# A change to a kernel

A Trainium2 kernel in raw Bass. Each change is traced through the code before it is run; then its result is given, and at the end why.

## The inputs

From the reference program:

~~~python
kernel_name = 'mk_conv_seq_d4_conv_nchw512_24daa1'
~~~

The reference program's inputs, by name, type and shape:

~~~text
x: float32 [2, 512, 32, 32]
L0_conv_bn1_g: float32 [512]
L0_conv_bn1_b: float32 [512]
L0_conv_bn2_g: float32 [512]
L0_conv_bn2_b: float32 [512]
L0_conv_qw: float32 [8, 64, 64]
L0_conv_kw: float32 [8, 64, 64]
L0_conv_vw: float32 [8, 64, 64]
L0_conv_out_w: float32 [512, 512]
L0_conv_out_b: float32 [512]
L0_conv_off_dw_w: float32 [64, 1, 6, 6]
L0_conv_off_dw_b: float32 [64]
L0_conv_off_pw_w: float32 [2, 64]
L0_conv_cpb_w1: float32 [2, 128]
L0_conv_cpb_b1: float32 [128]
L0_conv_cpb_w2: float32 [128, 128]
L0_conv_cpb_b2: float32 [128]
L0_conv_cpb_w3: float32 [128, 1]
L0_conv_cpb_b3: float32 [1]
L0_conv_mlp_w1: float32 [2048, 512]
L0_conv_mlp_b1: float32 [2048]
L0_conv_mlp_w2: float32 [512, 2048]
L0_conv_mlp_b2: float32 [512]
L1_conv_dw_w: float32 [256, 1, 3, 3]
L1_conv_dw_b: float32 [256]
L1_conv_pw_w: float32 [512, 256, 1, 1]
L1_conv_pw_b: float32 [512]
L1_conv_off_w: float32 [18, 512, 3, 3]
L1_conv_off_b: float32 [18]
L1_conv_dc_w: float32 [512, 512, 3, 3]
L1_conv_dc_b: float32 [512]
L1_conv_ln_g: float32 [512]
L1_conv_ln_b: float32 [512]
L1_conv_a_dw_w: float32 [256, 1, 3, 3]
L1_conv_a_dw_b: float32 [256]
L1_conv_a_pw_w: float32 [512, 256, 1, 1]
L1_conv_a_pw_b: float32 [512]
L2_conv_wq: float32 [64, 512]
L2_conv_bq: float32 [64]
L2_conv_wk: float32 [64, 512]
L2_conv_bk: float32 [64]
L2_conv_wv: float32 [512, 512]
L2_conv_bv: float32 [512]
L2_conv_gamma: float32 [1]
L3_conv_gn_scale: float32 [512]
L3_conv_gn_bias: float32 [512]
L3_conv_W_qkv: float32 [512, 1536]
L3_conv_b_qkv: float32 [1536]
L3_conv_W_out: float32 [512, 512]
L3_conv_b_out: float32 [512]
~~~

## The kernel

This version passes the check below. Parts that the changes do not touch are left out, as marked.

~~~python
from contextlib import ExitStack
import math
import numpy as np
import concourse.bass as bass
from concourse import mybir
F32 = mybir.dt.float32
F32R = mybir.dt.float32r
BF16 = mybir.dt.bfloat16
I32 = mybir.dt.int32
U32 = mybir.dt.uint32
ALU = mybir.AluOpType
ACT = mybir.ActivationFunctionType
AX = mybir.AxisListType
P = 128
B, C, H, W = 2, 512, 32, 32
HW = H * W
TOK = B * HW
CT = C // P
NF = 512
NT = TOK // NF
GROUPS, DH = 8, 64
PAIRS = CT * B
NJ = 64
HID = 4 * C
class Scope:
    used = []
    def __init__(self, nc, stack, tag):
        self.nc, self.stack, self.tag = nc, stack, tag
    def sb(self, name, shape, dt=F32, side=None):
        return self.stack.enter_context(self.nc.sbuf_tensor(f"{self.tag}_{name}", shape, dt, side=side))
    def ps(self, name, shape):
        return self.stack.enter_context(self.nc.psum_tensor(f"{self.tag}_{name}", shape, F32))
    def sem(self, name):
        sem = self.stack.enter_context(self.nc.semaphore(f"{self.tag}_{name}"))
        self.used.append(sem)
        return sem
    def block(self):
        return self.stack.enter_context(self.nc.Block())
def clear_semaphores(nc):
    with nc.Block() as block:
        @block.gpsimd
        def _(pool):
            for sem in Scope.used:
                pool.sem_clear(sem)
    Scope.used.clear()
def layer0_sampling(nc, d, g):
    with ExitStack() as stack:
        s = Scope(nc, stack, "smp")
        Q, KBD, VBD, POS, PX, W1P = g["Q"], g["KBD"], g["VBD"], g["POS"], g["POSX"], g["W1P"]
        vec, ident = g["vec"], g["ident"]
        V = g["V"]
        XN = g["X"]
        QW = s.sb("qw", [P, CT, P])
        KW = s.sb("kw", [P, CT, P])
        VW = s.sb("vw", [P, CT, DH])
        PR = H + 4
        QP = s.sb("qpad", [P, PAIRS * PR + 4, W + 2])
        s1 = s.sb("s1", [P, CT])
        OFF = s.sb("off", [P, PAIRS * 9, 8])
        PWB = s.sb("pwb", [P, 2, 2, P])
        GP = s.sb("gpix", [P, 2, PAIRS * 2 * NJ])
        TH = GP[:].rearrange("p a (r h j) -> p a r h j", r=PAIRS, h=2)
        VG = s.sb("vgrid", [P, 2, PAIRS * 2 * NJ])
        OFG = VG[:, 0, 0:PAIRS * NJ]
# ... lines 65 to 77 stand in the diff
                                                        s.sem("pwb_ready"), s.sem("off_mm"), s.sem("tanh_done"))
        grid, hx_a, hx_ready, hy_a, hy_ready, sm_ready = (s.sem("grid"), s.sem("hx_a"), s.sem("hx_ready"),
                                                          s.sem("hy_a"), s.sem("hy_ready"), s.sem("sm_ready"))
        xt_mm, xt_ready = s.sem("xt_mm"), s.sem("xt_ready")
        kv_mm, kv_ready, k_mm, kbd_ready, v_mm, vbd_ready = (s.sem("kv_mm"), s.sem("kv_ready"), s.sem("k_mm"),
                                                             s.sem("kbd_ready"), s.sem("v_mm"), s.sem("vbd_ready"))
        qflat = QP[:].rearrange("p h w -> p (h w)")
        U = [qflat[:, i * P * 32:(i + 1) * P * 32].rearrange("p (g q) -> p g q", q=32) for i in range(2)]
        NTM = qflat[:, 2 * P * 32:2 * P * 32 + P * 8].rearrange("p (g e) -> p g e", e=8)
        REST = qflat[:, 2 * P * 32 + P * 8:2 * P * 32 + P * 13].rearrange("p (k m) -> p k m", m=P)
        NTB, W1R, W1S = REST[:, 0, :], REST[:, 1:3, :], REST[:, 3:5, :]
        UB = s.sb("ub", [P, P, 32], BF16)
        W1F = s.sb("w1f", [P, P])
        W1B = s.sb("w1b", [P, 3, P], BF16)
        pos_step, pos_abs, pos_ln, pos_sgn, w1_step = (s.sem("pos_step"), s.sem("pos_abs"), s.sem("pos_ln"),
                                                       s.sem("pos_sgn"), s.sem("w1_step"))
        block = s.block()
        NQ = CT * NT
        @block.sync
# ... lines 97 to 129 stand in the diff
                    i = t * NT + n
                    if i >= 4:
                        pe.wait_ge(q_ready, i - 3)
# ... lines 133 to 138 stand in the diff
                if i >= 2:
                    pe.wait_ge(xt_ready, i - 1)
                for k in range(4):
                    col = b * HW + (half * 4 + k) * P
                    mm = pe.transpose(pt[:, i % 2, k, :], XN[:, t, col:col + P], ident[:])
                mm.then_inc(xt_mm, 1)
            pe.wait_ge(gelu_done, 1)
            pe.wait_ge(pwb_ready, 4)
            pe.wait_ge(q_ready, NQ)
            for xy in range(2):
                for gh in range(2):
# ... lines 150 to 165 stand in the diff
            mm.then_inc(k_mm, 1)
            for pr in range(PAIRS):
                for gh in range(2):
                    r = slice(gh * DH, gh * DH + DH)
                    mm = pe.matmul(pt[r, pr % 2, pr // 2, 0:DH] if gh == 0 else pq[r, pr % 2, pr // 2 * DH:pr // 2 * DH + DH],
                                   KV[r, pr, :], VW[r, pr // B, :], start=True, stop=True)
# ... lines 172 to 177 stand in the diff
                act.copy(Q[:, t, n * NF:(n + 1) * NF], pq[:, i % 4, :]).then_inc(q_ready, 1)
            for i in range(PAIRS * 2):
# ... lines 180 to 186 stand in the diff
            for xy in range(2):
                for gh in range(2):
                    act.wait_ge(off_mm, xy * 2 + gh + 1)
                    act.activation(TH[:, xy, :, gh, :], pq[:, xy * 2 + gh, :].rearrange("p (a j) -> p a j", j=NJ),
                                   ACT.Tanh).then_inc(tanh_done, 1)
            act.wait_ge(grid, 7)
            act.activation(HX[:], GP[:, 0, :], ACT.Abs, bias=V("neg_px")).then_inc(hx_a, 1)
# ... lines 194 to 200 stand in the diff
                    act.activation(U[1], U[1], ACT.Ln, bias=1.0).then_inc(pos_ln, 1)
                    act.activation(U[0], U[0], ACT.Sign).then_inc(pos_sgn, 1)
                if c >= 2:
                    act.wait_ge(sm_ready, c - 1)
                act.activation(HYA[:, c % 2, :], GP[:, 1, :], ACT.Abs, bias=V("neg_py", c)).then_inc(hy_a, 1)
                act.wait_ge(hy_a, c + 1)
                act.activation(HYA[:, c % 2, :], HYA[:, c % 2, :], ACT.Relu, bias=1.0, scale=-1.0
                               ).then_inc(hy_ready, 1)
        @block.vector
        def _(v):
# ... lines 211 to 236 stand in the diff
                    else:
# ... lines 238 to 244 stand in the diff
                src = src[:, :] if part == 0 else src
                v.tensor_copy(W1B[:, part, :], src).then_inc(w1_step, 1)
                n += 1
                v.wait_ge(w1_step, n)
                if part < 2:
                    v.tensor_tensor(W1R[:, part, :], src, W1B[:, part, :], ALU.subtract).then_inc(w1_step, 1)
                    n += 1
                    v.wait_ge(w1_step, n)
            v.tensor_scalar(W1S[:, 0, :], W1B[:, 0, :], V("w_part", 0), None, ALU.mult).then_inc(w1_step, 1)
            n += 1
            for part in (1, 2):
                v.wait_ge(w1_step, n)
                v.scalar_tensor_tensor(W1S[:, part % 2, :], W1B[:, part, :], V("w_part", part), W1S[:, 1 - part % 2, :],
# ... lines 258 to 263 left out
            jg = vec[:, V.at["j_grid"]:V.at["j_grid"] + 2 * NJ].rearrange("p (a j) -> p a j", a=2)
            for xy in range(2):
                th = TH[:, xy].rearrange("p a g j -> p (a g) j")
                v.scalar_tensor_tensor(VG[:, xy, :].rearrange("p (a j) -> p a j", j=NJ), th, 4.0,
                                       jg[:, xy, :].unsqueeze(1).broadcast_to([P, 2 * PAIRS, NJ]),
# ... lines 269 to 281 left out
                                   ).then_inc(pos_step, 1)
            v.wait_ge(pos_step, 2)
            v.tensor_tensor(NTM, VG[:, 0, :].rearrange("p (g e) -> p g e", e=8),
                            vec[:, V.at["j_mask"]:V.at["j_mask"] + 8].unsqueeze(1).broadcast_to([P, P, 8]),
                            ALU.mult).then_inc(pos_step, 1)
            v.wait_ge(pos_step, 3)
            v.tensor_reduce(NTB, NTM, AX.X, ALU.add).then_inc(pos_step, 1)
            v.wait_ge(pos_step, 4)
# ... lines 290 to 295 stand in the diff
            n = 6
            for part in range(3):
# ... lines 298 to 303 stand in the diff
                else:
                    v.scalar_tensor_tensor(POS[:], UB[:], V("u_part", part), POS[:], ALU.mult, ALU.add).then_inc(pos_step, 1)
                n += 1
                if part < 2:
                    v.tensor_tensor(U[0], U[0], UB[:], ALU.subtract).then_inc(pos_step, 1)
                    n += 1
            v.wait_ge(pos_step, n)
# ... lines 311 to 316 stand in the diff
            for gh in range(2):
                r = slice(gh * DH, gh * DH + DH)
                v.tensor_scalar(KBD[r, :, gh * NJ:(gh + 1) * NJ], po[r, :].rearrange("p (a j) -> p a j", j=NJ),
                                DH ** -0.5, None, ALU.mult).then_inc(kbd_ready, 1)
            v.wait_ge(v_mm, 1)
            for gh in range(2):
                r = slice(gh * DH, gh * DH + DH)
                for par in range(2):
                    src = pt[r, par, :, 0:DH] if gh == 0 else pq[r, par, 0:4 * DH].rearrange("p (a o) -> p a o", o=DH)
                    v.tensor_copy(VBD[r, par:PAIRS:2, gh * DH:(gh + 1) * DH], src).then_inc(vbd_ready, 1)
def layer0_bias(nc, d, g):
    with ExitStack() as stack:
        s = Scope(nc, stack, "cpb")
        POS, POSX, W1P, V = g["POS"], g["POSX"], g["W1P"], g["V"]
        KPI = 16
        ITERS = GROUPS * B * NJ // KPI
# ... lines 333 to 345 left out
        w_in, split, win_zero, win_ready = s.sem("w_in"), s.sem("split"), s.sem("win_zero"), s.sem("win_ready")
# ... lines 347 to 362 left out
        def quad_of(quad):
            c, half = divmod(quad, 2)
            return half, c // 2, c % 2, c
        def spread(eng, group, slot):
            eng.tensor_tensor(EXP[:, slot].rearrange("p (y x) -> p y x", x=W),
                              POSX[:, group, :].broadcast_to([P, H, W]),
                              POS[:, group, :].rearrange("p o y -> p y o").broadcast_to([P, H, W]),
# ... lines 370 to 372 left out
        def _(sp):
# ... lines 374 to 378 left out
            sp.dma_start(W2F[:], d["cpb_w2"]).then_inc(w_in, 16)
# ... lines 380 to 384 left out
            store(slice(ITERS, ITERS + 1))
# ... lines 386 to 388 left out
        def _(pool):
            for slot in range(2):
                spread(pool, slice(slot, slot + 1), slot)
# ... lines 392 to 402 left out
        def _(pe):
            def layer1(quad):
                half, slot, j, _ = quad_of(quad)
                for r in range(4):
                    rows = slice(32 * r, 32 * r + 32)
                    mm = pe.matmul(z1[:, r, :], W1P[rows, j, :], EXP[rows, slot, half * NF:(half + 1) * NF],
# ... lines 409 to 486 left out
        def _(v):
# ... lines 488 to 495 left out
            v.wait_ge(w_in, 16)
# ... lines 497 to 518 left out
def layer0_attention(nc, d, g):
    with ExitStack() as stack:
        s = Scope(nc, stack, "att")
        Q, KBD, VBD, AO, ident = g["Q"], g["KBD"], g["VBD"], g["AO"], g["ident"]
        NC = HW // P
        qf, af = Q[:].rearrange("p t n -> p (t n)"), AO[:].rearrange("p t n -> p (t n)")
        BS = s.sb("bs", [P, 3, HW])
        E = s.sb("e", [P, 3, NC * 2, NJ])
# ... lines 527 to 538 left out
        def _(sp):
            for a in range(PAIRS):
# ... lines 541 to 546 left out
            for u in range(3):
                sp.wait_ge(bias_in[u], 16 * len(range(u, PAIRS, 3)))
        @block.tensor
        def _(pe):
            def products(a):
# ... lines 552 to 554 left out
                for c in range(NC):
                    pe.matmul(ps[:, a % 2, c, :], qf[:, a * HW + c * P:a * HW + (c + 1) * P], KBD[:, a, :],
                              start=True, stop=False)
                    mm = pe.matmul(ps[:, a % 2, c, :], BS[:, a % 3, c * P:(c + 1) * P], ident[:], start=False, stop=True)
                mm.then_inc(sim_mm, 1)
            def turn(a):
# ... lines 561 to 563 left out
                for c in range(NC):
                    mm = pe.transpose(pa[:, c, :], E[:, a % 3, 2 * c:2 * c + 2, :].rearrange("p h j -> p (h j)"), ident[:])
                    if c % 4 == 3:
                        mm.then_inc(at_mm, 1)
            def values(a):
                for n in range(2):
# ... lines 570 to 572 left out
                    pe.matmul(pv[:, n, :], VBD[:, a, :], AT[:, a % 2, n * NF:(n + 1) * NF], start=True, stop=True
# ... lines 574 to 576 left out
            for a in range(PAIRS):
                if a + 2 < PAIRS:
# ... lines 579 to 582 left out
            values(PAIRS - 1)
        @block.vector
        def _(v):
            def shift(a):
                u = a % 2
                sim = ps[:, u].rearrange("p c (h j) -> p (c h) j", j=NJ)
# ... lines 589 to 593 left out
                v.tensor_tensor(E[:, a % 3], sim, MX[:, u, :].unsqueeze(2).broadcast_to([P, NC * 2, NJ]), ALU.subtract
                                ).then_inc(shifted, 1)
            def divide(a):
# ... lines 597 to 602 left out
                v.tensor_tensor(E[:, a % 3], E[:, a % 3], SU[:, u, :].unsqueeze(2).broadcast_to([P, NC * 2, NJ]), ALU.mult
# ... lines 604 to 606 left out
            for a in range(PAIRS):
                divide(a)
                if a + 2 < PAIRS:
                    shift(a + 2)
        @block.scalar
        def _(act):
# ... lines 613 to 620 left out
            for a in range(PAIRS):
                if a + 1 < PAIRS:
# ... lines 623 to 631 left out
            outputs(PAIRS - 1)
def layer0_mlp(nc, d, g):
    with ExitStack() as stack:
        s = Scope(nc, stack, "mlp")
        X, AO, WO, W1, W2, V = g["X"], g["AO"], g["WO"], g["W1"], g["W2"], g["V"]
# ... lines 637 to 645 left out
        py = s.ps("py", [P, CT, NF])
# ... lines 647 to 665 left out
        def _(pe):
            def three(out, i, cols, xa, xb, first, last):
# ... lines 668 to 670 left out
                return pe.matmul(out, a, xb, start=False, stop=last)
# ... lines 672 to 674 left out
            with pe.Fori(0, NT) as n:
# ... lines 676 to 678 left out
                def second(m):
# ... lines 680 to 683 left out
                    for o in range(CT):
                        if m == 0:
                            pe.wait_ge(y_ready, n * CT + o + 1)
                        mm = three(py[:, o, :], i, slice(o * P, (o + 1) * P), HA[:, m % 2, :], HB[:, m % 2, :],
                                   m == 0, m == HT - 1)
                    mm.then_inc(h_free, 1)
                for m in range(CT):
                    pe.wait_ge(hid_ready, n * HT + m + 1)
                    for k in range(CT):
# ... lines 693 to 696 left out
                        mm = three(ph[:, m, :], k, slice(m * P, (m + 1) * P), AA[:, k, :], AB[:, k, :], k == 0, k == CT - 1)
                    mm.then_inc(proj_mm, 1)
                for m in range(HT):
# ... lines 700 to 705 left out
                    for k in range(CT):
# ... lines 707 to 709 left out
                        mm = three(ph[:, m % 4, :], i, slice(k * P, (k + 1) * P), XA[:, k, :], XB[:, k, :],
# ... lines 711 to 716 left out
        def _(act):
            act.sem_inc(hid_ready, 4)
            with act.Fori(0, NT) as n:
# ... lines 720 to 753 left out
        def _(pool):
            with pool.Fori(0, NT) as n:
# ... lines 756 to 759 left out
        def _(v):
# ... lines 761 to 764 left out
            with v.Fori(0, NT) as n:
# ... lines 766 to 796 left out
def layer1(nc, d, g):
    with ExitStack() as stack:
        s = Scope(nc, stack, "dc")
        X, GATE, V, ident, WX = g["X"], g["GATE"], g["V"], g["ident"], g["X_AS_WEIGHTS"]
        HP = H + 4
        TAPS, K2 = 9, 2
        CHUNKS = HW // P
        S = NT * TAPS * 4
        SLOTS, GR, YR = 3, 4, 4
        def early(*tiles):
            with ExitStack() as room:
                t = Scope(nc, room, "dc")
                return [t.sb(*tile) for tile in tiles]
        PW, junk = early(("pw", [P, K2, C]), ("junk", [P, HW]))
        DH = s.sb("dh", [P, CT, TOK], F32R)
# ... lines 812 to 816 left out
        XP, OFW, DG, APW = early(("xp", [P, K2 * B, H + 2, W + 2]), ("ofw", [P, CT, TAPS, 32]), ("dg", [P, TAPS, P]),
# ... lines 818 to 823 left out
        ST = s.sb("st", [P, CT, NT, 6])
# ... lines 825 to 827 left out
        OT = s.sb("ot", [P, NT, 18, 4])
        A = {n: s.sb(n, [P, S]) for n in ("py", "px", "fy", "fx", "gy", "gx")}
# ... lines 830 to 835 left out
        LM, LR, LN = (s.sb("lm", [P, NT, 4, 2]), s.sb("lr", [P, NT, 4]), s.sb("ln", [P, NT, 4]))
        py = s.ps("py4", [P, CT, NF])
        pn = s.ps("pn", [P, CT, NF])
        po, pg, pt = pn[:, 0, :], pn[:, 1, :], pn[:, 2, :]
        x_spill = nc.dram_tensor("x_spill", (P, CT * TOK), F32).ap()
        table = [[nc.dram_tensor(f"conv_out{u}{b}", (HP * HP, C), F32).ap() for b in range(B)] for u in range(SLOTS)]
# ... lines 842 to 845 left out
        in_a, w_in, grid_in, dcb_in = s.sem("in_a"), s.sem("w_in"), s.sem("grid_in"), s.sem("dcb_in")
        spilled, wr_in = s.sem("spilled"), s.sem("wr_in")
        zeroed, xp_ready, dw_step = s.sem("zeroed"), s.sem("xp_ready"), s.sem("dw_step")
        edged, dg_ready, dw_mm, dw_ready, one_ready = (s.sem("edged"), s.sem("dg_ready"), s.sem("dw_mm"), s.sem("dw_ready"),
# ... lines 850 to 862 left out
        part, sampled = s.sem("part"), s.sem("sampled")
# ... lines 864 to 869 left out
        LAST = [(PLACE[TAPS - 1, n // 2]) * CHUNKS + (n % 2) * 4 + 4 for n in range(NT)]
# ... lines 871 to 873 left out
        def _(sp):
# ... lines 875 to 885 left out
            sp.wait_ge(zeroed, 3)
            for k in range(CT):
                sp.dma_start(OFW[:, k, :, 0:18], d["off_wT"].rearrange("t (k p) o -> k p t o", p=P)[k]).then_inc(w_in, 16)
            edge = 2 * HP + 2
            gaps = H - 1
            for u in range(SLOTS):
                for b in range(B):
                    rows = table[u][b]
                    sp.dma_start(rows[0:edge, :], ZERO[0:edge, :]).then_inc(borders, 16)
                    sp.dma_start(rows[HP * HP - edge:, :], ZERO[0:edge, :]).then_inc(borders, 16)
                    middle = rows[edge + W:edge + W + gaps * HP, :].rearrange("(y x) c -> y x c", x=HP)[:, 0:4, :]
                    sp.dma_start(middle, ZERO[0:gaps, :].unsqueeze(1).broadcast_to([gaps, 4, C])).then_inc(borders, 16)
            weights(1)
            for i, (tap, b) in enumerate(ORDER):
# ... lines 900 to 902 left out
                for c in range(CHUNKS):
                    j = i * CHUNKS + c
                    sp.wait_ge(ys_ready, j + 1)
                    for y in range(4):
                        sp.dma_start(pixels[2 + c * 4 + y, 2:2 + W, :], YS[y * W:(y + 1) * W, j % YR, :]).then_inc(stored[j % YR], 16)
# ... lines 908 to 915 left out
        def _(pool):
            pool.memset(XP[:, :, 0:H + 2:H + 1, :], 0.0).then_inc(edged, 1)
            pool.memset(XP[:, :, 1:H + 1, 0:W + 2:W + 1], 0.0).then_inc(edged, 1)
            pool.memset(DP[:], 0.0).then_inc(zeroed, 1)
            pool.memset(OFW[:], 0.0).then_inc(zeroed, 1)
            pool.memset(ZERO[:], 0.0).then_inc(zeroed, 1)
# ... lines 922 to 948 left out
        def _(pe):
            pe.wait_ge(xp_ready, B * K2)
            pe.wait_ge(edged, 2)
            pe.wait_ge(dg_ready, TAPS)
            for half in range(2):
                for tap in range(TAPS):
                    ky, kx = divmod(tap, 3)
                    mm = pe.matmul(pn[:, half, :], DG[:, tap, :], XP[:, B * K2 - 1, ky + 16 * half:ky + 16 * half + 16, kx:kx + W],
# ... lines 957 to 959 left out
            for n in range(NT):
# ... lines 961 to 970 left out
            pe.wait_ge(w_in, 16 * CT)
            pe.wait_ge(d_ready, CT * B)
            for k in range(CT):
                for tap in range(TAPS):
                    ky, kx = divmod(tap, 3)
                    for n in range(NT):
                        b, half = divmod(n, 2)
                        mm = pe.matmul(po[32 * n:32 * n + 32, :], OFW[:, k, tap, :],
                                       DP[:, k, b, 1 + ky + 16 * half:17 + ky + 16 * half, 1 + kx:1 + kx + W],
# ... lines 980 to 982 left out
            for q in range(4):
                mm = pe.transpose(pt[:, q * P:(q + 1) * P], OF[:, q * P:(q + 1) * P], ident[:])
# ... lines 985 to 993 left out
            for i, (tap, b) in enumerate(ORDER):
                pe.wait_ge(wh_ready, tap + 1)
                pe.wait_ge(wl_ready, tap + 1)
                for c in range(CHUNKS):
                    j = i * CHUNKS + c
                    pixels = slice(b * HW + c * P, b * HW + (c + 1) * P)
# ... lines 1000 to 1007 left out
            for n in range(NT):
                for q in range(4):
                    pe.wait_ge(normed, n * 4 + q + 1)
                    for m in range(CT):
                        if q == 0 and n:
                            pe.wait_ge(sig, (n - 1) * CT + m + 1)
                        mm = pe.transpose(pn[:, m, q * P:(q + 1) * P], ACC[:, n * 4 + q, m * P:(m + 1) * P], ident[:])
                mm.then_inc(n_mm, 1)
                cols = slice(n * NF, (n + 1) * NF)
# ... lines 1017 to 1025 left out
        def _(act):
            for b, t in HALVES:
                act.copy(XP[:, t * B + b, 1:H + 1, 1:W + 1], X[:, t, b * HW:(b + 1) * HW].rearrange("p (h w) -> p h w", h=H)
                         ).then_inc(xp_ready, 1)
            for tap in range(TAPS):
                act.activation(DG[:, tap, :], ident[:], ACT.Copy, scale=V("dw_w", TAPS + tap)).then_inc(dg_ready, 1)
            act.copy(ONE[:], ident[:]).then_inc(one_ready, 1)
            for k in range(K2):
                for b in range(B):
                    act.activation(junk[:], X[:, K2 + k, b * HW:(b + 1) * HW], ACT.Copy, scale=1.0 / HW,
# ... lines 1036 to 1041 left out
            act.wait_ge(zeroed, 1)
# ... lines 1043 to 1050 left out
            for n in range(NT):
                b, half = divmod(n, 2)
                for m in range(CT):
                    act.wait_ge(pw_mm, n * CT + m + 1)
                    act.activation(DP[:, m, b, 2 + 16 * half:18 + 16 * half, 2:2 + W],
                                   py[:, m, :].rearrange("p (h w) -> p h w", w=W), ACT.Identity, bias=V("pw_b", m)
# ... lines 1057 to 1060 left out
            for b in range(B):
                for m in range(CT):
                    act.wait_ge(d_ready, b * CT + m + 1)
                    act.copy(DH[:, m, b * HW:(b + 1) * HW].rearrange("p (h w) -> p h w", h=H),
                             DP[:, m, b, 2:2 + H, 2:2 + W]).then_inc(dh_ready, 1)
# ... lines 1066 to 1069 left out
            act.activation(OF[:], po, ACT.Identity, bias=V("off_b")).then_inc(of_ready, 1)
# ... lines 1071 to 1075 left out
            def moments(n, q):
                i = n * 4 + q
                act.wait_ge(sampled, LAST[n] - 3 + q)
                act.activation(LJ[:], ACC[:, i, :], ACT.Copy, scale=-1.0 / C, accum_out=LM[:, n, q, 0:1]).then_inc(l_mean, 1)
# ... lines 1080 to 1083 left out
            def deviations(n):
                act.activation(LR[:, n, :], LM[:, n, :, 1], ACT.Sqrt, scale=1.0 / C, bias=V("eps5")).then_inc(l_std, 1)
                act.wait_ge(l_shift, n + 1)
                for q in range(4):
                    act.activation(ACC[:, n * 4 + q, :], ACC[:, n * 4 + q, :], ACT.Identity, scale=LR[:, n, q:q + 1],
                                   bias=LN[:, n, q:q + 1]).then_inc(normed, 1)
            def gates(n):
                act.wait_ge(n_mm, n + 1)
                for m in range(CT):
# ... lines 1093 to 1096 left out
                    act.activation(OUT[:, m, :], pn[:, m, :], ACT.Sigmoid, bias=V("ln_b", m), scale=V("ln_g", m)
# ... lines 1098 to 1110 left out
            for n in range(NT):
                for q in range(4) if n < NT - 1 else range(2, 4):
                    moments(n, q)
                deviations(n)
                if n == NT - 2:
                    moments(NT - 1, 0)
                    moments(NT - 1, 1)
                gates(n)
        @block.vector
        def _(v):
            v.wait_ge(edged, 2)
            for i, (b, t) in enumerate(HALVES[:-1]):
                v.wait_ge(xp_ready, i + 1)
                o = DW[:, t, b * HW:(b + 1) * HW].rearrange("p (h w) -> p h w", h=H)
                for tap in range(TAPS):
                    ky, kx = divmod(tap, 3)
                    src = XP[:, t * B + b, ky:ky + H, kx:kx + W]
# ... lines 1128 to 1132 left out
            for b in range(B):
                for half in range(2):
                    for m in range(CT):
                        v.wait_ge(d_raw, (b * 2 + half) * CT + m + 1)
                        v.bn_stats(ST[:, m, b * 2 + half, :], DP[:, m, b, 2 + 16 * half:18 + 16 * half, 2:2 + W]
# ... lines 1138 to 1144 left out
                for m in range(CT):
                    o = DP[:, m, b, 2:2 + H, 2:2 + W]
# ... lines 1147 to 1171 left out
            for name in "yx":
                v.tensor_scalar(A["p" + name][:], A["p" + name][:], -2.0, float(H), ALU.max, ALU.min).then_inc(at, 1)
# ... lines 1174 to 1217 left out
            def sample(u, tap, b, c):
# ... lines 1219 to 1222 left out
                for k in range(4):
                    if k:
                        v.wait_ge(part, u * 3 + k)
                    v.scalar_tensor_tensor(o, G[:, u % GR, k // 2, (k % 2) * C:(k % 2 + 1) * C], WT[:, k, col:col + 1],
                                           DCB[:] if tap == 0 and k == 0 else o, ALU.mult, ALU.add
                                           ).then_inc(part if k < 3 else sampled, 1)
# ... lines 1229 to 1270 left out
def layer2(nc, d, g):
    with ExitStack() as stack:
        s = Scope(nc, stack, "lin")
        X, V, ident = g["X"], g["V"], g["ident"]
        D, NC = DH, HW // P
# ... lines 1276 to 1295 left out
        w_in, one, q_mm, q_raw, k_mm, k_raw = (s.sem("w_in"), s.sem("one"), s.sem("q_mm"), s.sem("q_raw"),
                                               s.sem("k_mm"), s.sem("k_raw"))
        q_low, q_high, q_exp, q_ready = s.sem("q_low"), s.sem("q_high"), s.sem("q_exp"), s.sem("q_ready")
# ... lines 1299 to 1306 left out
        def _(sp):
            sp.dma_start(WQ[:], d["wqT"].rearrange("(k p) o -> p k o", p=P)).then_inc(w_in, 16)
            sp.dma_start(WK[:], d["wkT"].rearrange("(k p) o -> p k o", p=P)).then_inc(w_in, 16)
            sp.dma_start(WV[:], d["wvT"].rearrange("(k p) o -> p k o", p=P)).then_inc(w_in, 16)
            sp.dma_start(BK[:], d["bk_rows"]).then_inc(w_in, 16)
            sp.dma_start(BV[:], d["bv_rows"]).then_inc(w_in, 16)
            g["prefetch"](sp)
            sp.wait_ge(w_in, 80)
            g["prefetch_done"](sp)
        @block.tensor
        def _(pe):
            def queries(n):
                if n:
                    pe.wait_ge(q_raw, n)
                for k in range(CT):
                    mm = pe.matmul(pq[:], WQ[:, k, :], X[:, k, n * NF:(n + 1) * NF], start=(k == 0), stop=(k == CT - 1))
                mm.then_inc(q_mm, 1)
# ... lines 1324 to 1361 left out
            def outputs(b):
                pe.wait_ge(ksb_ready, b + 1)
                for n in range(2 * b, 2 * b + 2):
                    pe.wait_ge(q_ready, n + 1)
# ... lines 1366 to 1377 left out
            pe.wait_ge(w_in, 80)
# ... lines 1379 to 1397 left out
        def _(act):
            def keys(b):
                act.wait_ge(k_low, b + 1)
                act.activation(KM[:, b], KM[:, b], ACT.Exp, scale=PARAM).then_inc(k_exp, 1)
# ... lines 1402 to 1404 left out
            def query_exp(n):
                act.wait_ge(q_low, n + 1)
                act.activation(QM[:, n, :], QM[:, n, :], ACT.Exp, scale=PARAM).then_inc(q_exp, 1)
            act.wait_ge(w_in, 80)
# ... lines 1409 to 1423 left out
        def _(v):
            def outputs(b):
                for n in range(2 * b, 2 * b + 2):
# ... lines 1427 to 1429 left out
                    v.wait_ge(q_ready, n + 1)
# ... lines 1431 to 1437 left out
            v.wait_ge(w_in, 80)
            for b in range(B):
# ... lines 1440 to 1465 left out
                for n in range(2 * b, 2 * b + 2):
                    v.wait_ge(q_high, n + 1)
                    v.wait_ge(q_exp, n + 1)
                    v.tensor_tensor(QR[:, n, :], QR[:, n, :], QM[:, n, :], ALU.add).then_inc(q_ready, 1)
            outputs(B - 1)
def layer3_front(nc, d, g):
    with ExitStack() as stack:
        s = Scope(nc, stack, "gn")
        X, V = g["X"], g["V"]
        qk_parts, v_heads = g["qk_parts"], g["v_heads"]
        NC, HEADS, RING = HW // P, C // DH, 4
# ... lines 1477 to 1495 left out
        def _(sp):
# ... lines 1497 to 1513 left out
            for r in range(RING):
                sp.wait_ge(v_out[r], 16 * CHUNKS // RING)
                sp.wait_ge(part_out[r], 32 * NT * PER + 16)
# ... lines 1517 to 1541 left out
        def _(act):
# ... lines 1543 to 1545 left out
            for b in range(B):
                for m in range(2, CT):
                    act.activation(HN[:, m, b * HW:(b + 1) * HW], X[:, m, b * HW:(b + 1) * HW], ACT.Identity,
                                   bias=SH[:, m, b:b + 1], scale=RS[:, m, b:b + 1]).then_inc(hn_a, 1)
# ... lines 1550 to 1555 left out
        def _(v):
# ... lines 1557 to 1559 left out
            v.wait_ge(stats, CT * NT)
# ... lines 1561 to 1596 left out
def layer3_attention(nc, d, g):
    with ExitStack() as stack:
        s = Scope(nc, stack, "sa")
        AO, ident = g["AO"], g["ident"]
        qk_parts, v_heads = g["qk_parts"], g["v_heads"]
        af = AO[:].rearrange("p t n -> p (t n)")
        NC = HW // P
# ... lines 1604 to 1616 left out
        MM = s.sb("mm", [P, 2, UNITS], F32R)
# ... lines 1618 to 1622 left out
        po = s.ps("po", [P, 2, NF])
        pt, psm = s.ps("pt", [2 * UNITS, NF]), s.ps("psm", [P, NF])
        ones_set, rows_set, zeroed = s.sem("ones_set"), s.sem("rows_set"), s.sem("zeroed")
# ... lines 1626 to 1648 left out
        def _(sp):
            def load(pair):
                t, b = divmod(pair, B)
                j = pair % SLOTS
                q = [qk_parts[t, b, part].rearrange("(u e) n -> e u n", e=DH) for part in range(2)]
                k = [qk_parts[CT + t, b, part].rearrange("(u e) n -> e u n", e=DH) for part in range(2)]
                sp.dma_start(QA[0:DH, j].bitcast(F32), q[0]).then_inc(loaded[j], 16)
                sp.dma_start(KA[0:DH, j].bitcast(F32), k[0]).then_inc(loaded[j], 16)
                sp.dma_start(QA[DH:P, j].bitcast(F32), q[1]).then_inc(loaded[j], 16)
                sp.dma_start(KA[DH:P, j].bitcast(F32), k[0]).then_inc(loaded[j], 16)
                sp.dma_start(KB[0:DH, j].bitcast(F32), k[1]).then_inc(loaded[j], 16)
                sp.dma_start(QB[0:DH, j].bitcast(F32), q[0]).then_inc(loaded[j], 16)
                if pair >= SLOTS:
                    sp.dma_start(QB[DH:DH + 2, j].bitcast(F32), ZERO[:].unsqueeze(1).broadcast_to([2, 2, HW])
                                 ).then_inc(loaded[j], 16)
# ... lines 1664 to 1667 left out
            def maxima(pair):
                sp.wait_ge(mt_done, pair + 1)
                for u in range(2):
                    for part in range(2):
                        row, src = DH + part, (part * 2 + u) * NC
# ... lines 1673 to 1679 left out
            sp.wait_ge(zeroed, SLOTS + 1)
# ... lines 1681 to 1693 left out
        def _(pool):
            for j in range(SLOTS):
                pool.memset(KB[DH:DH + 2, j].rearrange("p u n -> p (u n)").bitcast(F32), -1.0).then_inc(rows_set, 1)
                pool.memset(QB[DH:DH + 2, j].rearrange("p u n -> p (u n)").bitcast(F32), 0.0).then_inc(zeroed, 1)
            pool.wait_ge(rows_set, SLOTS)
            pool.wait_ge(zeroed, SLOTS)
            pool.memset(ZERO[:], 0.0).then_inc(zeroed, 1)
            pool.wait_ge(zeroed, SLOTS + 1)
# ... lines 1702 to 1716 left out
        def _(pe):
# ... lines 1718 to 1727 left out
            def turn_maxima(pair):
# ... lines 1729 to 1731 left out
                pe.transpose(pt[:, 0:P], MM[:].rearrange("p a j -> p (a j)").bitcast(F32), ident[:]).then_inc(m_mm, 1)
# ... lines 1733 to 1750 left out
            def sums(pair, half):
# ... lines 1752 to 1760 left out
            pe.wait_ge(zeroed, SLOTS)
# ... lines 1762 to 1793 left out
        def _(act):
# ... lines 1795 to 1800 left out
            for pair in range(GS):
                for c in range(STEPS):
                    half, k = divmod(c, NC)
                    h = pair * 2 + half
                    for u in range(2):
# ... lines 1806 to 1808 left out
                        act.activation(ET[:, k, u, :], pb[:, u, :], ACT.Exp, scale=DH ** -0.5).then_inc(exp_done, 1)
# ... lines 1810 to 1812 left out
        def _(v):
# ... lines 1814 to 1841 left out
            def scale(pair, half):
# ... lines 1843 to 1846 left out
                v.tensor_tensor(af[:, at:at + NF], po[:, half, :], RC[:], ALU.mult).then_inc(out_ready, 1)
# ... lines 1848 to 1867 left out
def layer3_project(nc, d, g, out):
    with ExitStack() as stack:
        s = Scope(nc, stack, "op")
        X, AO, V = g["X"], g["AO"], g["V"]
        WO = g["W_OUT"]
        py = s.ps("py", [P, 2 * CT, NF])
        y_mm, x_ready, stored = s.sem("y_mm"), s.sem("x_ready"), s.sem("stored")
        x_in = s.sem("x_in")
# ... lines 1876 to 1878 left out
        def _(sp):
            sp.dma_start(X[:].rearrange("p t n -> p (t n)"), g["x_dram"]).then_inc(x_in, 16)
# ... lines 1881 to 1886 left out
            sp.wait_ge(stored, 16 * NT * CT)
# ... lines 1888 to 1899 left out
        def _(v):
            v.wait_ge(x_in, 16)
# ... lines 1902 to 1931 left out
    group, half, axis, term = p // 32, (p // 16) % 2, (p // 8) % 2, p % 8
# ... lines 1933 to 1951 left out
    n, tap, q = (a.reshape(1, -1) for a in np.meshgrid(np.arange(NT), np.arange(9), np.arange(4), indexing="ij"))
# ... lines 1953 to 1995 left out
        g["ident"] = s.sb("ident", [P, P])
# ... lines 1997 to 2004 left out
            g["Q"] = a.sb("q", [P, CT, TOK])
            attention = ExitStack()
            k = Scope(nc, attention, "l0k")
            g["KBD"], g["VBD"] = k.sb("kbd", [P, PAIRS, P], side="right"), k.sb("vbd", [P, PAIRS, P], side="right")
# ... lines 2009 to 2073 left out
~~~

## The check

Each version is built for the chip and then run in the instruction-level simulator with its race detector on. The run must end, and the outputs must be finite and agree with the reference within bounds. A version can fail by a data race, a semaphore race, a deadlock, NaN or inf, wrong values, a read of memory that it has not written, or a refusal by the build. The simulator fills memory that was never written with NaN and refuses most reads of bytes that still belong to an earlier tile. The race detector takes semaphore waits and drains, with what follows from them, as order. Queue order serves between TensorE's matmuls and transposes, except in the row-tile case below; on another engine it does not order a compute instruction's write after an earlier compute instruction's read, whatever the distance. It also counts as data races, when nothing orders them, two engines on one PSUM bank and 32-partition quadrant, reads included; two matmuls from different row tiles of one tiling mode into one bank and quadrant; and two Pool instructions in which different Q7 cores both read or both write the same 16 partitions, the cores being counted from each operand's start partition. A wait on an engine's compute instruction covers its earlier compute instructions. Most reads of SBUF or PSUM bytes last written under another tensor's name are refused, padding included.

## Change 1, to the kernel above

~~~diff
--- before.py
+++ after.py
@@ -65,13 +65,19 @@
         XNT = s.sb("xnt", [P, PAIRS, HW // P, P])
         KV = OFF[:].rearrange("p a x -> p (a x)")[:, 0:PAIRS * NJ].rearrange("p (a j) -> p a j", j=NJ)
         HX = s.sb("hx", [P, 2 * PAIRS * NJ])
+        ON_PE = 16
+        with ExitStack() as room:
+            DG = Scope(nc, room, "smp").sb("dg", [P, ON_PE, P])
         HYA = s.sb("hya", [P, 2, 2 * PAIRS * NJ])
         SM = XN[:].rearrange("p t n -> p (t n)").rearrange("p (c k) -> p c k", c=HW // P)
         pq = s.ps("pq", [P, 4, NF])
         pt = s.ps("pt", [P, 2, 4, P])
         pk = s.ps("pk", [P, PAIRS, NJ])
         po = s.ps("po", [P, NF])
-        x_in, small_in, w_in = s.sem("x_in"), s.sem("small_in"), s.sem("w_in")
+        x_in = [s.sem(f"x_in{t}") for t in range(CT)]
+        small_in, qw_in, w_in = s.sem("small_in"), s.sem("qw_in"), s.sem("w_in")
+        dg_ready, taps_mm = s.sem("dg_ready"), s.sem("taps_mm")
+        edged = s.sem("edged")
         zeroed, s1_ready, xn_ready = s.sem("zeroed"), s.sem("s1_ready"), s.sem("xn_ready")
         q_mm, q_ready, qp_ready = s.sem("q_mm"), s.sem("q_ready"), s.sem("qp_ready")
         tap, gelu_done, pwb_ready, off_mm, tanh_done = (s.sem("tap"), s.sem("gelu_done"),
@@ -97,33 +103,40 @@
         def _(sp):
             sp.dma_start(vec[:], d["vec"]).then_inc(small_in, 16)
             sp.dma_start(ident[:], d["ident"]).then_inc(small_in, 16)
-            for t in range(CT):
+            def load(t):
                 sp.dma_start(XN[:, t, :].rearrange("p (b n) -> p b n", b=B),
-                             d["x"].rearrange("b (t p) h w -> t p b (h w)", p=P)[t]).then_inc(x_in, 16)
+                             d["x"].rearrange("b (t p) h w -> t p b (h w)", p=P)[t]).then_inc(x_in[t], 16)
+            load(0)
             sp.wait_ge(zeroed, 1)
             for gh in range(2):
                 rows = slice(gh * DH, gh * DH + DH)
-                for tile, name in ((QW, "qwT"), (KW, "kwT")):
-                    sp.dma_start(tile[rows, :, gh * DH:gh * DH + DH],
-                                 d[name].rearrange("(t a) c o -> a c t o", a=2)[gh]).then_inc(w_in, 16)
+                sp.dma_start(QW[rows, :, gh * DH:gh * DH + DH],
+                             d["qwT"].rearrange("(t a) c o -> a c t o", a=2)[gh]).then_inc(qw_in, 16)
+            for t in range(1, CT):
+                load(t)
+            sp.wait_ge(zeroed, 2)
+            for gh in range(2):
+                rows = slice(gh * DH, gh * DH + DH)
+                sp.dma_start(KW[rows, :, gh * DH:gh * DH + DH],
+                             d["kwT"].rearrange("(t a) c o -> a c t o", a=2)[gh]).then_inc(w_in, 16)
                 sp.dma_start(VW[rows, :, :],
                              d["vwT"].rearrange("(t a) c o -> a c t o", a=2)[gh]).then_inc(w_in, 16)
             sp.dma_start(W1F[:], d["w1rows"]).then_inc(w_in, 16)
         @block.gpsimd
         def _(pool):
-            pool.memset(QW[:], 0.0)
+            pool.memset(QW[:], 0.0).then_inc(zeroed, 1)
             pool.memset(KW[:], 0.0).then_inc(zeroed, 1)
-            pool.memset(QP[:], 0.0).then_inc(zeroed, 1)
-            pool.memset(KBD[:], 0.0)
-            pool.memset(VBD[:], 0.0)
+            pool.memset(QP[:, :, 0:W + 2:W + 1], 0.0).then_inc(edged, 1)
+            pool.memset(QP[:, 0:1, 1:W + 1], 0.0).then_inc(edged, 1)
+            last = H + 1 + (PAIRS - 1) * PR
+            pool.memset(QP[:, H + 1:last, :].rearrange("p (r q) w -> p r q w", q=PR)[:, :, 0:4, 1:W + 1], 0.0).then_inc(edged, 1)
+            pool.memset(QP[:, last:, 1:W + 1], 0.0).then_inc(edged, 1)
             pool.memset(PWB[:], 0.0).then_inc(zeroed, 1)
-            pool.wait_ge(hx_ready, 1)
-            for c in range(HW // P):
-                pool.wait_ge(hy_ready, c + 1)
-                pool.tensor_tensor(SM[:, c, :], HX[:], HYA[:, c % 2, :], ALU.mult).then_inc(sm_ready, 1)
+            pool.memset(KBD[:], 0.0).then_inc(zeroed, 1)
+            pool.memset(VBD[:], 0.0).then_inc(zeroed, 1)
         @block.tensor
         def _(pe):
-            pe.wait_ge(w_in, 7 * 16)
+            pe.wait_ge(qw_in, 2 * 16)
             for t in range(CT):
                 pe.wait_ge(xn_ready, t + 1)
                 for n in range(NT):
@@ -133,6 +146,14 @@
                     pe.matmul(pq[:, i % 4, :], QW[:, t, :], XN[:, t, n * NF:(n + 1) * NF],
                               start=True, stop=True).then_inc(q_mm, 1)
             pe.wait_ge(small_in, 32)
+            pe.wait_ge(dg_ready, ON_PE)
+            pe.wait_ge(edged, 4)
+            pe.wait_ge(qp_ready, NQ)
+            for k in range(ON_PE):
+                dy, dx = divmod(36 - ON_PE + k, 6)
+                images = QP[:, 0:PAIRS * PR, dx:dx + 29:4].rearrange("p (r q) x -> p r q x", q=PR)[:, :, dy:dy + 29:4, :]
+                mm = pe.matmul(po[:], DG[:, k, :], images, start=(k == 0), stop=(k == ON_PE - 1))
+            mm.then_inc(taps_mm, 1)
             for i in range(PAIRS * 2):
                 pr, half = divmod(i, 2)
                 t, b = divmod(pr, B)
@@ -150,16 +171,17 @@
                     pe.matmul(pq[:, xy * 2 + gh, :], PWB[:, xy, gh, :], OFG,
                               start=True, stop=True).then_inc(off_mm, 1)
             pe.wait_ge(xt_ready, PAIRS * 2)
-            pe.wait_ge(sm_ready, HW // P)
-            for pr in range(PAIRS):
-                for gh in range(2):
-                    for c in range(HW // P):
+            for c in range(HW // P):
+                pe.wait_ge(sm_ready, c + 1)
+                for pr in range(PAIRS):
+                    for gh in range(2):
                         mm = pe.matmul(pk[gh * DH:(gh + 1) * DH, pr, :],
                                        XNT[:, pr, c, gh * DH:(gh + 1) * DH],
                                        SM[:, c, (pr * 2 + gh) * NJ:(pr * 2 + gh + 1) * NJ],
-                                       start=(c == 0), stop=(c == HW // P - 1))
+                                       start=(c == 0 and pr == 0), stop=(c == HW // P - 1 and pr == PAIRS - 1))
             mm.then_inc(kv_mm, 1)
             pe.wait_ge(kv_ready, 1)
+            pe.wait_ge(w_in, 5 * 16)
             for t in range(CT):
                 mm = pe.matmul(po[:, t * B * NJ:(t + 1) * B * NJ], KW[:, t, :],
                                KV[:, t * B:(t + 1) * B, :], start=True, stop=True)
@@ -172,6 +194,9 @@
             mm.then_inc(v_mm, 1)
         @block.scalar
         def _(act):
+            act.wait_ge(small_in, 32)
+            for k in range(ON_PE):
+                act.activation(DG[:, k, :], ident[:], ACT.Copy, scale=V("off_dw_w", 36 - ON_PE + k)).then_inc(dg_ready, 1)
             for i in range(NQ):
                 act.wait_ge(q_mm, i + 1)
                 t, n = divmod(i, NT)
@@ -180,7 +205,7 @@
                 pr, half = divmod(i, 2)
                 act.wait_ge(xt_mm, i + 1)
                 act.copy(XNT[:, pr, half * 4:half * 4 + 4, :], pt[:, i % 2, :, :]).then_inc(xt_ready, 1)
-            act.wait_ge(tap, 36)
+            act.wait_ge(tap, 36 - ON_PE + 1)
             act.activation(OFG.rearrange("p (a j) -> p a j", j=NJ),
                            OFF[:].rearrange("p (a y) x -> p a (y x)", y=9)[:, :, 0:NJ], ACT.Gelu,
                            bias=V("off_dw_b")).then_inc(gelu_done, 1)
@@ -194,7 +219,7 @@
             act.wait_ge(hx_a, 1)
             act.activation(HX[:], HX[:], ACT.Relu, bias=1.0, scale=-1.0).then_inc(hx_ready, 1)
             for c in range(HW // P):
-                if c == 1:
+                if c == 2:
                     act.wait_ge(pos_step, 5)
                     act.activation(U[1], U[0], ACT.Abs).then_inc(pos_abs, 1)
                     act.wait_ge(pos_abs, 1)
@@ -211,26 +236,37 @@
             v.wait_ge(small_in, 32)
             v.tensor_scalar(s1[:], V("bn1_g", 0, CT), 1.0 / math.sqrt(1.0 + 1e-5), None, ALU.mult).then_inc(s1_ready, 1)
             v.wait_ge(s1_ready, 1)
-            v.wait_ge(x_in, CT * 16)
-            for t in range(CT):
+            def normalise(t):
+                v.wait_ge(x_in[t], 16)
                 v.tensor_scalar(XN[:, t, :], XN[:, t, :], s1[:, t:t + 1], V("bn1_b", t), ALU.mult, ALU.add
                                 ).then_inc(xn_ready, 1)
+            def queries(t):
+                for n in range(NT):
+                    b, half = divmod(n, 2)
+                    row = (t * B + b) * PR + 1 + half * (NF // W)
+                    v.wait_ge(q_ready, t * NT + n + 1)
+                    v.tensor_copy(QP[:, row:row + NF // W, 1:W + 1],
+                                  Q[:, t, n * NF:(n + 1) * NF].rearrange("p (h w) -> p h w", w=W)).then_inc(qp_ready, 1)
+            normalise(0)
+            normalise(1)
             v.wait_ge(zeroed, 3)
             for xy in range(2):
                 for gh in range(2):
                     r = slice(gh * DH, gh * DH + DH)
                     v.tensor_copy(PWB[r, xy, gh, :], V("off_pw_w", xy)[r].broadcast_to([DH, P])).then_inc(pwb_ready, 1)
-            for i in range(NQ):
-                t, n = divmod(i, NT)
-                b, half = divmod(n, 2)
-                row = (t * B + b) * PR + 1 + half * (NF // W)
-                v.wait_ge(q_ready, i + 1)
-                v.tensor_copy(QP[:, row:row + NF // W, 1:W + 1], Q[:, t, n * NF:(n + 1) * NF].rearrange("p (h w) -> p h w", w=W)
-                              ).then_inc(qp_ready, 1)
+            queries(0)
+            normalise(2)
+            queries(1)
+            normalise(3)
+            queries(2)
+            queries(3)
             v.wait_ge(qp_ready, NQ)
+            v.wait_ge(edged, 4)
             n = 0
             for dy in range(6):
                 for dx in range(6):
+                    if n == 36 - ON_PE:
+                        break
                     src = QP[:, dy:dy + PAIRS * PR - 3:4, dx:dx + 29:4]
                     if n == 0:
                         v.tensor_scalar(OFF[:], src, V("off_dw_w", 0), None, ALU.mult).then_inc(tap, 1)
@@ -238,7 +274,11 @@
                         v.wait_ge(tap, n)
                         v.scalar_tensor_tensor(OFF[:], src, V("off_dw_w", n), OFF[:], ALU.mult, ALU.add).then_inc(tap, 1)
                     n += 1
-            v.wait_ge(w_in, 7 * 16)
+            v.wait_ge(taps_mm, 1)
+            v.wait_ge(tap, n)
+            sums = OFF[:].rearrange("p (a y) x -> p a (y x)", y=9)[:, :, 0:NJ]
+            v.tensor_tensor(sums, sums, po[:].rearrange("p (a j) -> p a j", j=NJ), ALU.add).then_inc(tap, 1)
+            v.wait_ge(w_in, 5 * 16)
             n = 0
             for part in range(3):
                 src = W1F if part == 0 else W1R[:, part - 1]
@@ -290,6 +330,12 @@
             gq = vec[:, V.at["grid_q"]:V.at["grid_q"] + 32]
             v.tensor_tensor(U[0], gq.unsqueeze(1).broadcast_to([P, P, 32]),
                             NTB.unsqueeze(2).broadcast_to([P, P, 32]), ALU.subtract).then_inc(pos_step, 1)
+            def hats(*chunks):
+                v.wait_ge(hx_ready, 1)
+                for c in chunks:
+                    v.wait_ge(hy_ready, c + 1)
+                    v.tensor_tensor(SM[:, c, :], HX[:], HYA[:, c % 2, :], ALU.mult).then_inc(sm_ready, 1)
+            hats(0, 1)
             v.wait_ge(pos_ln, 1)
             v.wait_ge(pos_sgn, 1)
             v.tensor_tensor(U[0], U[0], U[1], ALU.mult).then_inc(pos_step, 1)
@@ -298,6 +344,7 @@
                 v.wait_ge(pos_step, n)
                 v.tensor_copy(UB[:], U[0]).then_inc(pos_step, 1)
                 n += 1
+                hats(2 * part + 2, 2 * part + 3)
                 v.wait_ge(pos_step, n)
                 if part == 0:
                     v.tensor_scalar(POS[:], UB[:], V("u_part", 0), V("u_one"), ALU.mult, ALU.add).then_inc(pos_step, 1)
@@ -311,6 +358,7 @@
             v.tensor_scalar(PX[:], POS[:], V("axis_mask", 0), None, ALU.mult).then_inc(pos_step, 1)
             v.wait_ge(pos_step, n + 1)
             v.tensor_scalar(POS[:], POS[:], V("axis_mask", 1), None, ALU.mult).then_inc(pos_step, 1)
+            v.wait_ge(zeroed, 5)
             v.wait_ge(kv_mm, 1)
             v.tensor_copy(KV, pk[:]).then_inc(kv_ready, 1)
             v.wait_ge(k_mm, 1)
~~~

### Trace

1. Hunks in order.
- Allocation: `DG` [P,16,P] is opened and closed in `room`, then `HYA` is allocated. `x_in` becomes four semaphores; `qw_in`, `dg_ready`, `taps_mm`, `edged` are new.
- Sync: x loads are split, QW goes to `qw_in`, and KW/VW/W1F stay on `w_in`.
- Pool: `zeroed` is renumbered, QP gets four edge memsets, KBD/VBD memsets move last, and the SM products leave.
- PE: a `qw_in` wait, 16 diagonal matmuls into `po`, the kv loop reordered over `pk` with new start flags, and a later `w_in` wait.
- ACT: DG is built first, the `tap` wait is 21, and the U work moves to c == 2.
- Vector: normalise and queries are interleaved, taps stop at 20, a sum with `po` is added, `hats` writes SM, and `zeroed` 5 is awaited.

2. DG and HYA. DG is 16*128*4 = 8192 B per partition. HYA is 2*1024*4 = 8192 B. They occupy the same bytes exactly, so space does not grow. Can HYA be written while PE still reads DG? The first HYA write on ACT (c=0) comes after `act.wait_ge(off_mm, xy * 2 + gh + 1)`, and the `off_mm` matmuls follow the DG matmuls on PE. A wait on an engine's compute instruction covers its earlier compute instructions, so reads of DG are ended. The DG writes precede those reads by `pe.wait_ge(dg_ready, ON_PE)`. Each HYA half is fully written by Abs before Relu and the product read it, so no byte is read under the name DG left there.

3. DMA counts. QW has two DMAs, giving 32, matching `2 * 16`. `w_in` now has KW 2, VW 2 and W1F 1, giving 80, matching `5 * 16` in both waits. Both are full totals, so no partial sum can meet them. `x_in[t]` has one DMA each and a wait of 16. Sharing one semaphore for partial waits would have been unsafe by the Trainium skill's DMA page, and the split avoids it.

4. `zeroed`: QW 1, KW 2, PWB 3, KBD 4, VBD 5, all from Pool. Sync waits 1 before the QW DMA and 2 before KW. Vector waits 3 before PWB, and 5 before the KBD and VBD copies. VW gets no memset, but its two DMAs write all of rows 0-63 and 64-127. PE reads the zeros of QW through `zeroed` then `qw_in`, and those of KW through `zeroed` then `w_in`.

5. Is any byte of QP left as NaN? QP has 8*36+4 = 292 rows of 34 columns. Slice `0:W + 2:W + 1` gives columns 0 and 33 on all rows. Image rows are 36pr+1 to 36pr+32. Row 0 is set. `last` = 33+252 = 285; rows 33..284 are 252 = 7*36, with q 0:4 giving rows 33-36, 69-72, ..., 249-252. Rows 285-291 are the last memset. Images are written by `queries` at row (t*2+b)*36+1 plus 0 or 16. All 292 rows are covered. The memsets and the copies touch disjoint elements, and `v.wait_ge(zeroed, 3)` puts the edge memsets before the copies besides. Readers wait for `edged` 4 and `qp_ready` 16 on both engines.

6. The PE taps. k=0 is tap 20, (3,2); k=15 is tap 35, (5,5). Columns for dx=5 are 5,9,...,33, eight of them; rows for dy=5 in an image are 5,...,33, inside q=36. The moving operand is 8*8*8 = 512, with three free dims, and the output is one 2 KiB bank. The absolute row is 36r+dy+4y, the same as the Vector slice `dy:dy + PAIRS * PR - 3:4`, whose 72 rows are nine per pair. DG holds ident times `off_dw_w` of the same index, so the transposed diagonal multiplies each channel. Start at k=0 and stop at k=15 form one group in `po`.

7. Vector taps. n runs 0..19; n=20 is met at dy=3, dx=2, where the inner loop breaks. For dy=4 and dy=5 it breaks at dx=0 again, so nothing is added twice. `tap` is 20, `v.wait_ge(tap, n)` waits 20, and the sum raises it to 21. ACT waits 36-16+1 = 21. The sum takes OFF in SBUF and `po` in PSUM, one PSUM input, [P,8,64] on both; the ninth row is unused by the Gelu slice.

8. Is `po` reused too early? The k matmuls write it after `pe.wait_ge(kv_ready, 1)`, a Vector increment after the sum. Closed. QP reuse as W1R and U: Vector waited `taps_mm` 1 and `tap` 20 before the first write there, so PE's and its own reads are done.

9. Early progress. Vector normalises t=0 and 1, then waits `q_ready` 4. PE t=0 needs `qw_in` 32 and `xn_ready` 1. ACT first needs only `small_in` for DG, then copies. Then normalise(2) needs the third load, and queries(1) needs `q_ready` 8, from t=1, already normalised. normalise(3) precedes queries(2) and queries(3), which need 12 and 16. PE's slot wait `i - 3` is met by ACT, which never waits on Vector there. No cycle appears.

10. kv loop. `pk` is 8*64*4 = 2048 B, one bank. At c=0, pr=0 the gh=0 matmul clears the written-bits of quadrants 0-1, and gh=1 those of 2-3. By the Trainium skill's PSUM page a start clears the bank on the written quadrants only. At c=0, pr=1..7, start is false and bits of those columns are clear, so data is overwritten. At c=1..7 all bits are set and sums grow. No later start in this bank clears a partial. K is 128 for both gh, so only column tiles differ. The stop flag at c=7, pr=7 has no effect on the data.

11. SM overlays XN. Can Vector write SM while PE still transposes XN? `hats` waits `hx_ready`, from ACT after it waited for `xt_mm` 16 in the XNT copies; the query matmuls are earlier on PE. Closed. SM chunk c is 1024 floats, and PE waits `sm_ready` c+1.

12. The ACT/Vector handshake. ACT does c=0 and 1 without waiting on `sm_ready`, giving `hy_ready` 2. At c=2 it waits `pos_step` 5, which Vector has raised before `hats(0, 1)`. Vector takes both, `sm_ready` is 2, and waits `pos_ln` and `pos_sgn`, which ACT raises before its own `sm_ready` 1 wait. part 0: `hats(2, 3)`; ACT c=2 needs 1 and c=3 needs 2, both met. part 1: chunks 4 and 5 need 3 and 4. part 2: 6 and 7 need 5 and 6. Each wait c-1 means chunk c-2, the last user of that half, is done. All eight chunks are produced. With the old c == 1 position `hats(0, 1)` would still find `pos_step` 5, so the order is not tight.

13. Does `grid` 7 arrive before `hats`? Its increments are in lines left out. In the passing version ACT needed it before U, while Vector waited on `pos_ln` right where `hats(0, 1)` now stands, so any Vector increments are earlier. The added wait creates no new cycle.

14. Later PSUM reuse. The v matmuls write `pq` and `pt`; PE reached them past `xt_ready` 16 and `sm_ready` 8, and the latter follows ACT's tanh reads through `hx_ready`. Moving the products from Pool to Vector keeps that path. UB and POS steps between the `hats` calls still have their `pos_step` waits, since `v.wait_ge(pos_step, n)` stands after the call.

15. Weighing. No fault was found. The riskiest new accesses are HYA over DG, closed by the `off_mm` waits on ACT, and the interleaved `pk` groups, closed by start only at c=0, pr=0 on each half. What remains is the builder's view of operand forms and the unseen lines. The forecast is a pass.

Verdict before the run: it passes the check (chance of passing: 88 in 100).

### Result

The version passed the check. It also gave the right result on a Trainium2 chip.

## Why change 1 passed

A near version failed with a data race:

~~~text
RaceCondition: Single-core race (core 0)
WRITE(l0k_kbd) without proper synchronization with prior op WRITE(l0k_kbd) which is Pool instruction #12, but this WRITE is only synchronized with Pool instructions through #11.
Prior Instruction I-76 :  PL Memset out=[dt.float32@l0k_kbd_set:[[1024, 128], [1, 1024]]] mode=Const constant=0 
[cut]
~~~

From that version to this one:

~~~diff
--- before.py
+++ after.py
@@ -133,5 +133,5 @@
             pool.memset(QP[:, last:, 1:W + 1], 0.0).then_inc(edged, 1)
             pool.memset(PWB[:], 0.0).then_inc(zeroed, 1)
-            pool.memset(KBD[:], 0.0)
+            pool.memset(KBD[:], 0.0).then_inc(zeroed, 1)
             pool.memset(VBD[:], 0.0).then_inc(zeroed, 1)
         @block.tensor
@@ -359,4 +359,5 @@
             v.wait_ge(pos_step, n + 1)
             v.tensor_scalar(POS[:], POS[:], V("axis_mask", 1), None, ALU.mult).then_inc(pos_step, 1)
+            v.wait_ge(zeroed, 5)
             v.wait_ge(kv_mm, 1)
             v.tensor_copy(KV, pk[:]).then_inc(kv_ready, 1)
~~~

The easiest place to break was the order between Pool's zeroing of `KBD` and `VBD` and Vector's later writes. The old kernel ordered them twice: both memsets came before the `PWB` memset, whose increment `v.wait_ge(zeroed, 3)` counted, and Pool's `tensor_tensor` into `SM` also came after the memsets, PE waited on `sm_ready`, and Vector waited on `kv_mm`. This change moves both memsets behind the `PWB` memset, past what `v.wait_ge(zeroed, 3)` covers, and moves those products to Vector (`hats`), so no Pool increment after the memsets is left in that chain either.

What keeps it right is `v.wait_ge(zeroed, 5)` with the increment on the `KBD` memset. The increments run QW 1, KW 2, PWB 3, KBD 4, VBD 5, so the wait covers both memsets before the `KBD` scale and the `VBD` copies.

The near version had neither line. `zeroed` ended at 4 and Vector's last direct wait on it was 3, so its Pool knowledge ended at the PWB memset, likely Pool #11. Its message names the `l0k_kbd` memset, Pool #12, as the unsynchronised prior write; the second write is likely Vector's `tensor_scalar` into `KBD[r, ...]`. The wait without the added increment would never be met (not run).

The deciding rule comes from the check's text and the message: only semaphore waits and drains, with what follows from them, order Pool's write before another engine's. The Trainium skill likewise calls the engines parallel unless a semaphore links them.

The trace in hindsight. The forecast was right. Step 4 decided it: it counted `zeroed` to 5 and placed Vector's wait before the `KBD` and `VBD` writes. It did not note that moving the `KBD` and `VBD` memsets behind `PWB` and the products off Pool had together removed the old order, and step 15 ranked HYA over DG and the `pk` groups as riskiest, passing over the place where the near version failed. Step 13 rested on left-out lines for `grid` 7; the result settles that doubt, since the run ended. It also settles step 15's doubt about operand forms, as the build accepted them, and the chip result was right too. The starts in `pk` of step 10 and the HYA reuse of step 2 raised no error.

To carry over. When work moves off an engine, list the earlier instructions of that engine that were ordered only through the moved work's semaphore. Give each a counted increment and a wait before another engine writes the same buffer.
